# A change to a kernel

A Trainium2 kernel in raw Bass for eight cores. Each change is traced through the code before it is run; then its result is given, and at the end why.

## The inputs

From the reference program:

~~~python
kernel_name = 'mk_recurrent_d1_jaxref_1024_19e06c'
def setup_inputs(seed: int = 0):
    np.random.seed(seed)
    _w = jnp.asarray
    def _L0_attn_setup():
        import jax, jax.numpy as jnp
        import numpy as np
        EMBED_DIM = 1024
        NUM_HEADS = 16
        CONTEXT = 250
        MAX_PERIOD = 10000.0
        HEAD_DIM = EMBED_DIM // NUM_HEADS
        def _apply_rope(q, k):
            B, H, T, D = q.shape
            ds = jnp.arange(D // 2, dtype=jnp.float32)
            freqs = jnp.exp(ds * (-np.log(MAX_PERIOD) * 2.0 / D))
            ts = jnp.arange(T, dtype=jnp.float32)
            ang = ts[:, None] * freqs[None, :]
            cos = jnp.cos(ang)
            sin = jnp.sin(ang)
            def rot(x):
                xr = x.reshape(B, H, T, D // 2, 2)
                xa, xb = (xr[..., 0], xr[..., 1])
                ya = xa * cos - xb * sin
                yb = xa * sin + xb * cos
                return jnp.stack([ya, yb], axis=-1).reshape(B, H, T, D)
            return (rot(q), rot(k))
        key = jax.random.key(seed)
        k1, k2, k3 = jax.random.split(key, 3)
        B, T = (2, 2048)
        query = jax.random.normal(k1, (B, T, EMBED_DIM), jnp.float32)
        in_proj_w = jax.random.normal(k2, (3 * EMBED_DIM, EMBED_DIM), jnp.float32) * EMBED_DIM ** (-0.5)
        out_proj_w = jax.random.normal(k3, (EMBED_DIM, EMBED_DIM), jnp.float32) * EMBED_DIM ** (-0.5)
        return {'query': query, 'in_proj_w': in_proj_w, 'out_proj_w': out_proj_w}
    _L0_attn_in = _L0_attn_setup()
    def _L0_ffn_setup():
        import jax, jax.numpy as jnp
        import numpy as np
        import math
        D_IN = 1024
        FEATURES = (4096, 4096, 1024)
        BATCH, SEQ = (8, 2048)
        def _conn_dense(kernel_bool, x):
            w = jnp.where(kernel_bool, jnp.float32(1.0), jnp.float32(-1.0))
            return x @ w
        key = jax.random.key(seed)
        kx, kk0, kk1, kk2 = jax.random.split(key, 4)
        x = jax.random.normal(kx, (BATCH, SEQ, D_IN), dtype=jnp.float32)
        k0 = jax.random.randint(kk0, (2 * D_IN, FEATURES[0]), 0, 2).astype(jnp.bool_)
        k1 = jax.random.randint(kk1, (FEATURES[0], FEATURES[1]), 0, 2).astype(jnp.bool_)
        k2 = jax.random.randint(kk2, (FEATURES[1], FEATURES[2]), 0, 2).astype(jnp.bool_)
        s0 = jnp.asarray(1.0 / math.sqrt(2 * D_IN), dtype=jnp.float32)
        s1 = jnp.asarray(1.0 / math.sqrt(FEATURES[0]), dtype=jnp.float32)
        s2 = jnp.asarray(1.0 / math.sqrt(FEATURES[1]), dtype=jnp.float32)
        return {'x': x, 'k0': k0, 'k1': k1, 'k2': k2, 's0': s0, 's1': s1, 's2': s2}
    _L0_ffn_in = _L0_ffn_setup()
    _d = {
        "L0_attn_query": _L0_attn_in["query"],
        "L0_attn_in_proj_w": _L0_attn_in["in_proj_w"],
        "L0_attn_out_proj_w": _L0_attn_in["out_proj_w"],
        "L0_ffn_k0": _L0_ffn_in["k0"],
        "L0_ffn_k1": _L0_ffn_in["k1"],
        "L0_ffn_k2": _L0_ffn_in["k2"],
        "L0_ffn_s0": _L0_ffn_in["s0"],
        "L0_ffn_s1": _L0_ffn_in["s1"],
        "L0_ffn_s2": _L0_ffn_in["s2"],
    }
    _x0 = _d["L0_attn_query"]
    _d["L0_attn_query"] = jax.random.normal(jax.random.fold_in(jax.random.key(seed), 1), (8, 2048, 1024), dtype=_x0.dtype)
    del _x0
    return _d
~~~

## The kernel

This version passes the check below. Parts that the changes do not touch are left out, as marked.

~~~python
import numpy as np
import ml_dtypes
import concourse.bass as bass
import concourse.mybir as mybir
from concourse.bass_utils import run_bass_kernel_spmd
F32 = mybir.dt.float32
F16 = mybir.dt.float16
BF16 = mybir.dt.bfloat16
F8 = mybir.dt.float8e4
U8 = mybir.dt.uint8
U16 = mybir.dt.uint16
U32 = mybir.dt.uint32
AF = mybir.ActivationFunctionType
ALU = mybir.AluOpType
T_SEQ = 2048
DM = 1024
NB = 4
NR = 7
NSG = 8
WARM = 96
WARM_LN = 10
NEG_BIG = -1.0e30
H2_SCALE = 2.0 ** -9
# ... lines 24 to 29 stand in the diff
M1, M6, M2, M7, M5, M4, M3 = range(7)
HF = 16 * 256
F2_PRODUCTS = [("M1", (0, 2), True), ("M2", (0, 2), False), ("M6", (1, 4), True), ("M7", (1, 4), False),
               ("M4", (1, 4), False), ("M5", (3, 5), True), ("M3", (3, 5), False)]
F1_, F2_, F6_, F7_, F4_, F5_, F3_ = range(7)
OUT_PLAIN = [(0, 0), (1, 0), (2, 0), (3, 0), (0, 1), (1, 1), (2, 1), (3, 1)]
OUT_ORDER = [(0, 0), (1, 0), (2, 0), (3, 0), (2, 1), (3, 1), (0, 1), (1, 1)]
OP_BANK = [6, 7, 0, 2, 1, 4, 6, 7]
# ... lines 38 to 52 left out
def build_nc():
# ... lines 54 to 56 left out
    dk0a = nc.dram_tensor("k0a", [8, 128, 4096], U8, kind="ExternalInput")
# ... lines 58 to 65 left out
    dout = nc.dram_tensor("out", [T_SEQ, DM], F32, kind="ExternalOutput")
# ... lines 67 to 77 left out
    ring = [sbuf(f"ring{i}", [128, 4096], U8) for i in range(NR)]
# ... lines 79 to 100 left out
    gb = [sbuf(f"g{i}", [128, 512], F32) for i in range(2)]
    ob = [sbuf(f"ob{i}", [128, 512], F32) for i in range(4)]
    q1, u2, u3, c22, c21, c12 = gb + ob
# ... lines 104 to 108 left out
    s1, s2, s3, s4 = (at_h1(name, form, 0, [128, 4096], F16)
                      for name, form in (("s1", H11), ("s2", H21), ("s3", H22), ("s4", T4)))
    y1 = at_h1("y1", T2, 0, [128, 1024], F32)
    y2 = at_h1("y2", T2, 1, [128, 1024], F32)
# ... lines 113 to 119 left out
    fin = sbuf("fin", [128, 1], F32)
# ... lines 121 to 124 left out
    ps = [nc.alloc_psum_tensor(f"ps{i}", [128, 512], F32) for i in range(8)]
    def sem(name):
        return nc.alloc_semaphore(name)
    s_x = [sem(f"dma_x{i}") for i in range(5)]
# ... lines 129 to 132 left out
    s_R = [sem(f"dma_ring{i}") for i in range(NR)]
    s_RC = [sem(f"dma_ring_cast{i}") for i in range(NR)]
    s_st = [sem(f"dma_ring_store{i}") for i in range(NR)]
# ... lines 136 to 138 left out
    s_k0b = [sem(f"dma_k0b{i}") for i in range(4)]
    s_ob = [sem(f"dma_ob{i}") for i in range(4)]
    s_out = [sem(f"dma_out{i}") for i in range(4)]
# ... lines 142 to 150 left out
    p_op = sem("pe_outproj")
# ... lines 152 to 174 left out
    v_w1 = sem("dve_w1_forms")
# ... lines 176 to 182 left out
    p_f2 = sem("pe_f2_product")
    a_y1 = sem("act_f2_first")
    a_silu = sem("act_silu")
    v_S = sem("dve_h2_forms")
    v_y2 = sem("dve_f2_y2")
    v_y3 = sem("dve_f2_y3")
    v_f21 = sem("dve_f2_c21")
    v_f22 = sem("dve_f2_c22")
    v_f12 = sem("dve_f2_c12")
# ... lines 192 to 199 left out
    v_mul = sem("dve_prod")
    v_out = sem("dve_out")
# ... lines 202 to 208 left out
    def pf2(b, q, i):
        return 14 * (b - 1) + 2 * q + i + 1
    def w2_done(b, q, i):
        return 8 + 6 * (b - 1) + 2 * (F1_, F2_, F3_).index(q) + i + 1
    def out_order(b):
        return OUT_ORDER if b else OUT_PLAIN
    def pw(b, s, j):
        return 7 * (NSG * b + s) + j + 1
    def f0_tile(t):
        return t // 4 * 2 + t % 4 // 2 + t % 2 * 16
# ... lines 219 to 225 stand in the diff
            if g in (3, 7):
                entries += [(b, "v", g // 4 * 2), (b, "v", g // 4 * 2 + 1)]
        for s in range(NSG):
            if b == 0:
                entries += [(0, "A11", s), (0, "A21", s), (0, "A22", s), (0, "A12", s)]
            else:
                entries += [(b, "w1", 7 * s + j) for j in range(7)]
        if b == 0:
            for half in range(2):
                entries += [(b, "w2", 4 * half + kg) for kg in range(3)]
                entries += [(b, "wo", 2 * half), (b, "wo", 2 * half + 1), (b, "w2", 4 * half + 3)]
        else:
            entries += [(b, "g2", 2 * q + i) for q in (F1_, F2_, F6_) for i in range(2)]
            entries += [(b, "wo", 0), (b, "wo", 1)]
            entries += [(b, "g2", 2 * q + i) for q in (F7_, F4_, F5_) for i in range(2)]
            entries += [(b, "wo", 2), (b, "wo", 3)]
            entries += [(b, "g2", 2 * F3_ + i) for i in range(2)]
    at = {key: n for n, key in enumerate(entries)}
    def wp_index(kind, i):
        return {"qk": i if i < 4 else i + 2, "v": 4 + i if i < 2 else 8 + i, "wo": 12 + i}[kind]
    def cast(n):
        return entries[n][1] in ("qk", "v", "wo")
    def landed(n):
        before = [cast(m) for m in range(n % NR, n + 1, NR)]
        return (s_RC if cast(n) else s_R)[n % NR], 16 * before.count(cast(n))
    stored = ("k0a", "A11", "A21", "A22", "A12")
    n_stores = [0] * NR
    readers = []
    for n, (b, kind, i) in enumerate(entries):
        r = {
            "qk": lambda: [(p_qk, 16 * b + 2 * i + 2)],
            "v": lambda: [(p_v, 8 * b + 4 * (i // 2) + 4)],
            "wo": lambda: [(p_op, 8 * b + 4 * (i // 2) + 4)],
            "k0a": lambda: [(p_main, m0(0, 4 * i + 3) + 1)],
# ... lines 260 to 263 left out
            "A12": lambda: [(p_w1, pw(0, i, M2))],
            "w1": lambda: [(p_w1, pw(b, i // 7, i % 7))],
            "w2": lambda: [(p_kg, 3 * (i // 4) + i % 4 + 1)] if i % 4 < 3 else [(p_main, m2(i) + 1)],
            "g2": lambda: [(p_f2, pf2(b, i // 2, 1))],
        }[kind]()
        if b == 0 and kind in stored:
# ... lines 270 to 282 stand in the diff
                else:
                    yield kind, g
            if g in (3, 7):
                for tt in range(4):
                    yield "v", 4 * (g // 4) + tt
    def ln_tile(b, k, part):
        t, r = divmod(k - part, 4)
        return [4 * (b + 1) + t] if b + 1 < NB and r == 0 and t >= 0 else []
# ... lines 291 to 313 left out
    with nc.Block() as block:
        @block.sync
        def _(e):
            def load(n):
                b, kind, i = entries[n]
                if cast(n):
                    return
                if n >= NR:
                    for sem_, value in readers[n - NR]:
                        e.wait_ge(sem_, value)
                if kind == "g2" and b == 1 and i == 2 * F6_:
                    e.wait_ge(s_stT1, 32)
                    e.wait_ge(s_stT, 96)
                src = {
                    "g2": lambda: {F1_: dk2.ap()[i % 2], F2_: dk2.ap()[2 + i % 2], F3_: dk2.ap()[6 + i % 2],
                                   F5_: dw2.ap()[0, i % 2], F6_: dw2.ap()[1, i % 2], F7_: dw2.ap()[2, i % 2],
                                   F4_: dw2.ap()[3, i % 2]}[i // 2],
                    "k0a": lambda: dk0a.ap()[i], "w0": lambda: dw0.ap()[i],
                    "A11": lambda: dk1.ap()[i, 0], "A21": lambda: dk1.ap()[i, 1],
                    "A22": lambda: dk1.ap()[i, 2], "A12": lambda: dk1.ap()[i, 3],
                    "w1": lambda: dw1.ap()[i // 7, i % 7], "w2": lambda: dk2.ap()[i],
                }[kind]()
                e.dma_start(ring[n % NR][:], src).then_inc(s_R[n % NR], 16)
            def store(n):
                b, kind, i = entries[n]
                src = ring[n % NR][:]
                if kind == "k0a":
                    e.wait_ge(v_w0, 3 * i + 3)
                    e.dma_start(dw0.ap()[i], src).then_inc(s_st[n % NR], 16)
                elif kind == "A11":
                    e.wait_ge(v_w1, w1(i, W_A11))
                    e.dma_start(dw1.ap()[i, M1], src).then_inc(s_st[n % NR], 16)
                elif kind == "A22":
                    e.wait_ge(v_w1, w1(i, W_A22))
                    e.dma_start(dw1.ap()[i, M4], src).then_inc(s_st[n % NR], 16)
                elif kind == "A12":
                    e.wait_ge(v_w1, w1(i, W_A12))
                    e.dma_start(dw1.ap()[i, M2], src).then_inc(s_st[n % NR], 16)
                elif kind == "A21":
                    e.wait_ge(v_w1, w1(i, W_S3))
                    e.dma_start(dw1.ap()[i, M7], src).then_inc(s_st[n % NR], 16)
            def store_S1_S2(s):
                e.wait_ge(v_w1, w1(s, W_S1))
# ... lines 357 to 362 left out
            def store_rest(s):
                for kind in ("A21", "A22", "A12"):
                    store(at[0, kind, s])
                store_S4(s)
            def store_out(b, n0, n1):
                for n in range(n0, n1):
                    tt, half = out_order(b)[n]
                    e.wait_ge(v_out, 8 * b + n + 1)
                    rows = slice(b * 512 + tt * 128, b * 512 + (tt + 1) * 128)
                    e.dma_start(dout.ap()[rows, half * 512:half * 512 + 512], ob[tt][:]).then_inc(s_out[tt], 16)
# ... lines 373 to 390 left out
            def load_x(b, j):
                if j or b:
                    e.wait_ge(v_xn, 4 * (b + 1) + j)
                row = (b + 1) * 512 + j * 128
                e.dma_start(xb[:], dx.ap()[row:row + 128, :]).then_inc(s_x[4], 16)
            for t in range(4):
                e.dma_start(xb0[t][:], dx.ap()[t * 128:(t + 1) * 128, :]).then_inc(s_x[t], 16)
# ... lines 398 to 401 left out
            def load_k0b(g):
                if g >= 4:
                    e.wait_ge(v_w0, 3 * (g - 4) + 2)
                e.dma_start(k0b[g % 4][:], dk0b.ap()[g]).then_inc(s_k0b[g % 4], 16)
            for n, (b, kind, i) in enumerate(entries):
# ... lines 407 to 412 left out
                if kind == "A12" and i:
                    store(at[0, "A11", i - 1])
                    store_S1_S2(i - 1)
                if b == 0 and n >= LAG and kind in ("qk", "k0a", "v"):
                    store(n - LAG)
                if b == 0 and kind == "w2":
                    if i == 0:
                        store(at[0, "A11", NSG - 1])
                        store_S1_S2(NSG - 1)
                        store_rest(NSG - 1)
                if b == 1 and kind == "w0" and i == 0:
                    for k in range(NR):
# ... lines 425 to 429 left out
                if kind == "w1" and i % 14 == 7 and b + 1 < NB:
# ... lines 431 to 434 left out
                if kind == "k0a":
                    load_k0b(i)
                if kind == "k0a" and i == 0:
                    load_tables(0)
                if kind == "k0a" and i == 5:
# ... lines 440 to 442 left out
                if kind == "w0":
                    if i == 0:
                        load_tables(b)
                    if i == 1 and b > 1:
                        store_out(b - 1, 4, 6)
                    if i == 3:
                        store_out(b - 1, 6 if b > 1 else 4, 8)
                if kind == "w2" and i == 7:
                    store_out(0, 0, 4)
                if kind == "g2" and i == 2 * F5_ + 1:
# ... lines 453 to 461 stand in the diff
                b, kind, i = entries[n]
# ... lines 463 to 472 stand in the diff
                        load_cast(n)
                for half in range(2):
                    load_cast(at[b, "wo", 2 * half])
                    load_cast(at[b, "wo", 2 * half + 1])
                    for tt, _ in out_order(b)[4 * half:4 * half + 4]:
                        if half == 0 and b == 0:
                            e.wait_ge(p_kg, 2)
                        elif half == 0:
                            e.wait_ge(a_rl, 3 * NSG * (b + 1))
                            e.wait_ge(p_f2, pf2(b, F2_, 1))
                        else:
                            e.wait_ge(s_out[tt], 16 * (2 * b + half))
                        rows = slice(b * 512 + tt * 128, b * 512 + (tt + 1) * 128)
                        e.dma_start(ob[tt][:], dx.ap()[rows, half * 512:half * 512 + 512]).then_inc(s_ob[tt], 16)
        @block.tensor
        def _(e):
            bank_free = {}
            def wait_bank(bk):
                if bk in bank_free:
                    e.wait_ge(*bank_free[bk])
            def ln_transposes(t, bk):
                e.wait_ge(v_xn, t + 1)
                wait_bank(bk)
                for c in range(8):
                    ins = e.transpose(ps[bk][:].bitcast(F16)[:, c * 128:(c + 1) * 128],
                                      xr[t % 2][:, c * 128:(c + 1) * 128], ident[:])
                ins.then_inc(p_xT, 1)
                bank_free[bk] = (a_xT, t + 1)
            def scores(b, p):
                c, i = divmod(p, 4)
                n = 32 * b + p
                for hh in range(2):
                    bk = 2 + 2 * (n % 2) + hh
                    wait_bank(bk)
                    o = hh * 64
                    for buf, kcol, scol, w in key_parts(b, i):
                        ins = e.matmul(ps[bk][:, scol:scol + w],
# ... lines 510 to 512 left out
                    ins.then_inc(p_sc, 1)
                    bank_free[bk] = (v_ttr, 2 * n + hh + 1)
            def prob_transposes(b, p):
# ... lines 516 to 520 left out
                for hh in range(2):
                    for o in range(f, 384, 128):
                        ins = e.transpose(ps[6][:].bitcast(F16)[:, hh * 384 + o:hh * 384 + o + 128],
                                          Pb[n % 2][:, hh * 384 + o:hh * 384 + o + 128], ident[:])
                ins.then_inc(p_pt, 1)
                bank_free[6] = (a_pt, n + 1)
            def attend(b, p):
# ... lines 528 to 535 left out
                for o in range(f, 384, 128):
                    kt = 4 * b + i - 2 + o // 128
                    for hh in range(2):
                        h = 2 * c + hh
                        ins = e.matmul(ps[7][hh * 64:hh * 64 + 64, i * 128:(i + 1) * 128],
# ... lines 541 to 543 left out
                ins.then_inc(p_av, 1)
                if i == 3:
                    bank_free[7] = (a_av, 8 * b + c + 1)
            def outproj(b, n):
                tt, half = out_order(b)[n]
                bk = OP_BANK[n] if b else 4 + tt
                if n % 4 == 0:
                    e.wait_ge(a_av, 8 * b + 8)
                    e.wait_ge(*landed(at[b, "wo", 2 * half]))
                    e.wait_ge(*landed(at[b, "wo", 2 * half + 1]))
                wait_bank(bk)
                for c in range(8):
                    w = ring[at[b, "wo", 2 * half + c // 4] % NR][:].bitcast(BF16)
                    ins = e.matmul(ps[bk][:], aT[:, c * 512 + tt * 128:c * 512 + tt * 128 + 128],
                                   w[:, c % 4 * 512:c % 4 * 512 + 512], start=c == 0, stop=c == 7)
                ins.then_inc(p_op, 1)
                bank_free[bk] = (v_mul, 8 * b + n + 1)
            def third_layer_0(b):
                for half in range(2):
                    for kg in range(4):
                        j = 4 * half + kg
                        e.wait_ge(v_w2, j + 1)
                        if half == 0 and kg < 2:
                            done = 4 * kg + 4
                            e.wait_ge(a_c11, done)
                            e.wait_ge(a_rl, 3 * done)
                        w = ring[at[0, "w2", j] % NR][:].bitcast(F8)
                        for tt in range(4):
                            if kg == 0:
                                wait_bank(tt)
                            for kc in range(8):
                                k = 8 * kg + kc
                                ins = e.matmul(ps[tt][:], h2[:, k * 512 + tt * 128:k * 512 + tt * 128 + 128],
                                               w[:, kc * 512:kc * 512 + 512], start=k == 0, stop=k == 31)
                            if kg == 3:
                                ins.then_inc(p_main, 1)
                                bank_free[tt] = (a_main, m2(4 * half + tt) + 1)
                            elif tt == 3:
                                ins.then_inc(p_kg, 1)
                        if half == 0 and kg == 1:
                            for p in range(28, 32):
                                attend(0, p)
                        if kg == 2:
                            for tt in range(4):
                                outproj(0, 4 * half + tt)
            def third_layer(b):
                for q, (name, banks, opens) in enumerate(F2_PRODUCTS):
                    for i in range(2):
                        n2 = 2 * (b - 1) + i
                        bk = banks[i]
                        if q in (F1_, F2_, F3_):
                            e.wait_ge(v_w2, w2_done(b, q, 1))
                        elif i == 0:
                            e.wait_ge(*landed(at[b, "g2", 2 * q]))
                            e.wait_ge(*landed(at[b, "g2", 2 * q + 1]))
                        if opens:
                            wait_bank(bk)
                        if q == F1_:
                            e.wait_ge(a_c11, NSG * (b + 1))
                        elif q == F2_:
                            e.wait_ge(a_y1, n2 + 1)
                            e.wait_ge(a_rl, 3 * NSG * (b + 1) - 1)
                            bank_free[bk] = (a_silu, 8 * (b - 1) + i + 1)
                        elif q == F6_:
                            e.wait_ge(v_S, 4 * (b - 1) + 2)
                        elif q == F7_:
                            e.wait_ge(v_S, 4 * (b - 1) + 3)
                            e.wait_ge(v_y2, n2 + 1)
                        elif q == F4_:
                            e.wait_ge(v_y3, n2 + 1)
                            bank_free[bk] = (v_f21, n2 + 1)
                        elif q == F3_:
                            e.wait_ge(v_S, 4 * (b - 1) + 4)
                            e.wait_ge(v_f22, n2 + 1)
                            bank_free[bk] = (v_f12, n2 + 1)
                        for kc in range(16):
                            w = ring[at[b, "g2", 2 * q + kc // 8] % NR][:].bitcast(F8)
                            col = kc * 256 + i * 128
                            if q == F1_:
                                lhs = h2[:, kc * 512 + i * 128:kc * 512 + i * 128 + 128]
                            elif q == F2_:
                                lhs = h2[:, (16 + kc) * 512 + i * 128:(16 + kc) * 512 + i * 128 + 128]
                            elif q == F4_:
                                lhs = h2[:, (16 + kc) * 512 + 256 + i * 128:(16 + kc) * 512 + 256 + i * 128 + 128]
                            else:
                                lhs = {F6_: s2, F7_: s3, F5_: s1, F3_: s4}[q][:, col:col + 128]
                            ins = e.matmul(ps[bk][:], lhs, w[:, kc % 8 * 512:kc % 8 * 512 + 512],
                                           start=opens and kc == 0, stop=kc == 15, skip_group_check=not opens)
                        ins.then_inc(p_f2, 1)
# ... lines 633 to 642 left out
            for i in range(WARM):
                e.transpose(ps[7][:].bitcast(F16)[:, 0:128], ident[:], ident[:])
            for t in range(4):
                ln_transposes(t, t)
                for i in range(WARM_LN):
                    e.transpose(ps[7][:].bitcast(F16)[:, 0:128], ident[:], ident[:])
            for b in range(NB):
# ... lines 650 to 654 left out
                for kind, j in phase_a(b):
                    if kind == "f":
                        bk = j % 3
                        wait_bank(bk)
                        n = at[b, "w0" if b else "k0a", j // 4]
# ... lines 660 to 664 left out
                        w = ring[n % NR][:].bitcast(F8)
                        for kc in range(8):
                            col = (j % 4 * 8 + kc) * 128
                            ins = e.matmul(ps[bk][:], w[:, col:col + 128], xn[:, kc * 512:kc * 512 + 512],
                                           start=kc == 0, stop=kc == 7)
                        ins.then_inc(p_main, 1)
                        bank_free[bk] = (a_main, m0(b, j) + 1)
                    elif kind == "v":
                        half, tt = divmod(j, 4)
                        bk = 6 + tt % 2
                        wait_bank(bk)
                        if tt == 0:
                            e.wait_ge(*landed(at[b, "v", 2 * half]))
                            e.wait_ge(*landed(at[b, "v", 2 * half + 1]))
                        for kc in range(8):
                            w = ring[at[b, "v", 2 * half + kc // 4] % NR][:].bitcast(BF16)
                            ins = e.matmul(ps[bk][:], xn[:, kc * 512 + tt * 128:kc * 512 + tt * 128 + 128],
                                           w[:, kc % 4 * 512:kc % 4 * 512 + 512], start=kc == 0, stop=kc == 7)
                        ins.then_inc(p_v, 1)
                        bank_free[bk] = (a_v, 8 * b + j + 1)
                    else:
                        isk = kind == "k"
                        bk = 4 + isk
                        wait_bank(bk)
# ... lines 689 to 692 left out
                        for kc in range(8):
                            col = (isk * 8 + kc) * 128
                            ins = e.matmul(ps[bk][:], w[:, col:col + 128],
                                           xn[:, kc * 512:kc * 512 + 512], start=kc == 0, stop=kc == 7)
                        ins.then_inc(p_qk, 1)
                        bank_free[bk] = (v_rope, 16 * b + 2 * j + isk + 1)
                e.wait_ge(v_rope, 16 * b + 16)
                for s in range(NSG):
                    n1 = NSG * b + s
                    for q in range(224):
                        j, ab, kc = q // 32, q % 32 // 16, q % 16
                        name, which, opens, form = PRODUCTS[j]
                        bk = f1_bank(s, which)
# ... lines 706 to 716 left out
                        if ab == 0 and kc == 0:
# ... lines 718 to 721 left out
                            elif j == M1:
                                e.wait_ge(v_w1, w1(s, W_A11))
# ... lines 724 to 727 left out
                            elif j == M2:
                                e.wait_ge(v_w1, w1(s, W_A12))
                                w = ring[at[0, "A12", s] % NR][:].bitcast(F8)
                            elif j == M7:
                                e.wait_ge(v_w1, w1(s, W_S3))
                                w = ring[at[0, "A21", s] % NR][:].bitcast(F8)
                            elif j == M5:
                                e.wait_ge(v_w1, w1(s, W_S1))
                                w = wS1[s % 2][:].bitcast(F8)
                            elif j == M4:
                                e.wait_ge(v_w1, w1(s, W_A22))
# ... lines 739 to 764 left out
                        ins = e.matmul(ps[bk][:, ab * 256:ab * 256 + 256],
# ... lines 766 to 769 left out
                        if ab == 1 and kc == 15:
                            ins.then_inc(p_w1, 1)
# ... lines 772 to 775 left out
        def _(e):
            def ln_inv(t):
# ... lines 778 to 781 left out
                e.activation(lnst[:, o + 15:o + 16], lnst[:, o + 14:o + 15], AF.Exp, scale=-0.5).then_inc(a_inv, 1)
# ... lines 783 to 801 left out
            def f1_q1(b, s):
# ... lines 803 to 806 left out
                elif b:
                    e.wait_ge(v_out, 8 * b)
                e.copy(q1[:], ps[f1_bank(s, 0)][:]).then_inc(a_q1, 1)
            def f1_c11(b, s):
                e.wait_ge(p_w1, pw(b, s, M2))
                e.activation(h2_half(s, 0, 0), pair(ps[f1_bank(s, 0)]), AF.Relu, scale=sg[:, 1:2]).then_inc(a_c11, 1)
            def f1_relu(b, s, which, ready, kh, nh):
                e.wait_ge(ready, NSG * b + s + 1)
                e.activation(h2_half(s, kh, nh), pair(which), AF.Relu, scale=sg[:, 1:2]).then_inc(a_rl, 1)
            def exps(b, p):
# ... lines 817 to 820 left out
                for hh in range(2):
                    e.wait_ge(v_ttr, 2 * n + hh + 1)
                    cs = slice(hh * 384 + f, hh * 384 + 384)
                    col = 2 * (n % 2) + hh
                    e.activation(Pb[n % 2][:, cs], Tb[n % 2][:, cs], AF.Exp, bias=mng[:, col:col + 1], scale=-1.0,
                                 accum_out=sums[:, col:col + 1]).then_inc(a_exp, 1)
            def normalise(b, p):
# ... lines 828 to 831 left out
                e.activation(pr, pr, AF.Copy, scale=rec[:, 2 * (n % 2):2 * (n % 2) + 1]).then_inc(a_p, 1)
            def form_S2(s, half):
                cols = slice(2048 * half, 2048 * half + 2048)
                e.wait_ge(v_w1, w1(s, W_Y))
# ... lines 836 to 840 left out
            def form_S4(s, half):
                z = wS4[s % 2][:, 2048 * half:2048 * half + 2048]
                e.wait_ge(v_w1, w1(s, W_Z))
                e.activation(z.bitcast(F8), z, AF.Copy, bias=-4.0, scale=2.0, saturate=False).then_inc(a_S4, 1)
# ... lines 845 to 861 left out
            def av_evict(b, c):
                e.wait_ge(p_av, 32 * b + 4 * c + 4)
                e.copy(aT[:, c * 512:(c + 1) * 512], ps[7][:]).then_inc(a_av, 1)
# ... lines 865 to 871 left out
            for b in range(NB):
                for kind, j in phase_a(b):
                    if kind == "f":
# ... lines 875 to 880 left out
                        e.activation(dst, pair(ps[j % 3]), AF.Relu, scale=sg[:, 0:1]).then_inc(a_main, 1)
                    elif kind == "v":
                        half, tt = divmod(j, 4)
# ... lines 884 to 887 left out
                        e.copy(vv[b % 2][:, tt * 1024 + half * 512:tt * 1024 + half * 512 + 512],
                               ps[6 + tt % 2][:]).then_inc(a_v, 1)
# ... lines 890 to 935 left out
                f1_relu(b, NSG - 1, c12, v_c12, 0, 1)
                if b:
                    for i in range(2):
                        cols = slice(512 * i, 512 * i + 512)
                        e.wait_ge(p_f2, pf2(b, F1_, i))
# ... lines 941 to 947 stand in the diff
                            e.wait_ge(v_w3, 7 * i + 3)
                            e.activation(wU[i][:].bitcast(F8), wQ[i][:], AF.Copy, bias=-3.0, scale=2.0,
                                         saturate=False).then_inc(a_T2, 1)
                        for i in range(2):
                            e.wait_ge(v_w3, 2 * i + 16)
                            e.activation(wQ[i][:].bitcast(F8), wQ[i][:], AF.Copy, bias=-4.0, scale=2.0,
# ... lines 954 to 958 left out
                    if b == 0:
                        src = ps[n % 4][:]
                        e.wait_ge(p_main, m2(n) + 1)
                    elif n < 2:
                        src = ps[F2_PRODUCTS[F2_][1][n]][:]
                        e.wait_ge(p_f2, pf2(b, F2_, n))
# ... lines 965 to 967 left out
                    elif n < 6:
                        src = y3[:, cols]
                        e.wait_ge(v_f22, n2 + 1)
                    else:
                        src = y2[:, cols]
                        e.wait_ge(v_f12, n2 + 1)
# ... lines 974 to 979 stand in the diff
            def ln_stat(t, buf, dma, count):
                o = 16 * (t % 2)
                e.wait_ge(dma, count)
                if t >= 2:
                    e.wait_ge(a_inv, t - 1)
# ... lines 985 to 1000 left out
            def conv0(g):
                n = at[0, "k0a", g]
                ka, kb = ring[n % NR], k0b[g % 4]
                e.wait_ge(s_k0b[g % 4], 16 * (g // 4 + 1))
                e.tensor_scalar(kb[:].bitcast(U32), kb[:].bitcast(U32), 0x01010101, None,
                                op0=ALU.bitwise_xor).then_inc(v_w0, 1)
                e.wait_ge(*landed(n))
                e.wait_ge(v_w0, 3 * g + 1)
                e.tensor_add(ka[:].bitcast(U16), ka[:].bitcast(U16), kb[:].bitcast(U16)).then_inc(v_w0, 1)
                e.wait_ge(v_w0, 3 * g + 2)
                e.tensor_scalar(ka[:].bitcast(U32), ka[:].bitcast(U32), 6, 0xC0C0C0C0, op0=ALU.logical_shift_left,
                                op1=ALU.bitwise_xor).then_inc(v_w0, 1)
            def w1_step(s, step):
                a, c, d, b = (ring[at[0, k, s] % NR][:] for k in ("A11", "A21", "A22", "A12"))
# ... lines 1015 to 1022 left out
                if step == W_X1:
                    e.wait_ge(*landed(at[0, "A21", s]))
                    e.wait_ge(*landed(at[0, "A22", s]))
                    if s >= 2:
                        e.wait_ge(p_w1, pw(0, s - 2, M5))
                        e.wait_ge(s_stS1[s % 2], 16 * (s // 2))
                    ins = add(x1, c, d)
                elif step == W_NA:
                    e.wait_ge(*landed(at[0, "A11", s]))
                    if s >= 2:
                        e.wait_ge(p_w1, pw(0, s - 2, M3))
# ... lines 1034 to 1040 stand in the diff
                    ins = bits(x1, 6, 0xC0C0C0C0)
                elif step == W_NC:
                    e.wait_ge(v_w1, w1(s, W_X1))
                    ins = bits(c, 0, 0x01010101)
                elif step == W_X3:
                    e.wait_ge(v_w1, w1(s, W_NC))
                    ins = add(c, a, c)
                elif step == W_S3:
                    e.wait_ge(v_w1, w1(s, W_X3))
                    ins = bits(c, 6, 0xC0C0C0C0)
                elif step == W_A11:
                    e.wait_ge(v_w1, w1(s, W_X3))
                    ins = bits(a, 7, 0xB8B8B8B8)
                elif step == W_A22:
                    ins = bits(d, 7, 0xB8B8B8B8)
                elif step == W_NY:
                    e.wait_ge(a_S2, 2 * s + 2)
                    ins = bits(y, 0, 0x03030303)
                elif step == W_Z:
                    e.wait_ge(*landed(at[0, "A12", s]))
                    e.wait_ge(v_w1, w1(s, W_NY))
                    ins = add(y, y, b)
                else:
                    e.wait_ge(v_w1, w1(s, W_Z))
                    ins = bits(b, 7, 0xB8B8B8B8)
                ins.then_inc(v_w1, 1)
            def weight_steps(s, *steps):
                for step in steps:
                    w1_step(s, step)
            def row_max(b, p):
# ... lines 1071 to 1074 left out
                for hh in range(2):
                    col = 2 * (n % 2) + hh
                    e.wait_ge(p_sc, 2 * n + hh + 1)
                    e.tensor_tensor_reduce(Tb[n % 2][:, hh * 384 + f:hh * 384 + 384],
                                           ps[2 + 2 * (n % 2) + hh][:, f:384], mask[:, f:384], scale=-0.125,
                                           scalar=3.0e38, op0=ALU.add, op1=ALU.min,
                                           accum_out=mng[:, col:col + 1]).then_inc(v_ttr, 1)
# ... lines 1082 to 1093 left out
            def conv2(kind, b, j):
                n = at[b, kind, j]
                w = ring[n % NR][:].bitcast(U32)
# ... lines 1097 to 1132 left out
            def h2_forms(b, *forms):
# ... lines 1134 to 1137 left out
                for form in forms:
# ... lines 1139 to 1142 left out
                    elif form == 2:
                        e.wait_ge(v_S, 4 * (b - 1) + 1)
                        e.tensor_sub(f(s2), f(s1), a(0, 0)).then_inc(v_S, 1)
                    elif form == 3:
                        e.tensor_sub(f(s3), a(0, 0), a(0, 1)).then_inc(v_S, 1)
# ... lines 1148 to 1159 stand in the diff
                if b:
                    e.wait_ge(a_silu, 8 * (b - 1) + n + 1)
                else:
                    e.wait_ge(a_main, m2(n) + 1)
                e.wait_ge(p_op, gn + 1)
                s = ps[OP_BANK[n] if b else 4 + tt]
                e.tensor_mul(gb[n % 2][:], gb[n % 2][:], s[:]).then_inc(v_mul, 1)
                e.wait_ge(s_ob[tt], 16 * (2 * b + half + 1))
                e.wait_ge(v_mul, gn + 1)
                e.tensor_add(ob[tt][:], gb[n % 2][:], ob[tt][:]).then_inc(v_out, 1)
# ... lines 1170 to 1182 left out
            def f1_u2(b, s):
# ... lines 1184 to 1186 left out
                e.tensor_add(u2[:], ps[f1_bank(s, 1)][:], q1[:]).then_inc(v_u2, 1)
            def f1_u3(b, s):
                e.wait_ge(p_w1, pw(b, s, M7))
                e.tensor_add(u3[:], ps[f1_bank(s, 1)][:], q1[:]).then_inc(v_u3, 1)
            def f1_c22(b, s):
# ... lines 1192 to 1196 left out
                e.tensor_add(c22[:], ps[f1_bank(s, 0)][:], u3[:]).then_inc(v_c22, 1)
            def f1_c21(b, s):
# ... lines 1199 to 1202 left out
                e.tensor_add(c21[:], ps[f1_bank(s, 1)][:], q1[:]).then_inc(v_c21, 1)
            def f1_c12(b, s):
# ... lines 1205 to 1208 left out
                e.tensor_add(c12[:], ps[f1_bank(s, 0)][:], u2[:]).then_inc(v_c12, 1)
            def rope(b, g, isk, own):
                n = 16 * b + 2 * g + isk
                dst = kT[b % 2] if isk else qT
                bank = ps[4 + isk]
# ... lines 1214 to 1217 left out
                e.stream_shuffle(sw[:], bank[:], swmask).then_inc(v_own, 1)
                e.tensor_mul(tr[:], bank[:], cosb[:]).then_inc(v_own, 1)
# ... lines 1220 to 1222 left out
                e.tensor_add(dst[:, g * 512:(g + 1) * 512], tr[:], sw[:]).then_inc(v_rope, 1)
                return own + 3
            e.memset(eps[:], 1e-5).then_inc(v_own, 1)
            own += 1
            own = ln_stat(0, xb0[0], s_x[0], 16)
            for t in range(1, 4):
# ... lines 1229 to 1234 stand in the diff
            e.wait_ge(v_own, own)
            e.tensor_scalar_add(sg[:], sg[:], -1.0).then_inc(v_own, 1)
            own += 1
            e.wait_ge(v_own, own)
            e.tensor_mul(sab[:], sg[:], sc[:]).then_inc(v_own, 1)
            own += 1
            e.wait_ge(v_own, own)
            e.tensor_scalar(fin[:], sc[:, 2:3], sab[:, 1:2], sab[:, 0:1], op0=ALU.mult, op1=ALU.mult).then_inc(v_own, 1)
            own += 1
            e.wait_ge(v_own, own)
            e.tensor_scalar_mul(fin[:], fin[:], 8.0 / H2_SCALE).then_inc(v_own, 1)
            own += 1
# ... lines 1247 to 1253 stand in the diff
                    for k in (0, 1):
                        e.wait_ge(s_stS1[k], 16 * 4)
# ... lines 1256 to 1267 stand in the diff
                    w1_step(0, W_A22)
                    e.wait_ge(s_mask, 16)
                else:
                    for tt in range(4):
                        e.wait_ge(s_out[tt], 16 * 2 * b)
                for k in range(16):
# ... lines 1274 to 1279 left out
                        f1_u3(b, s)
                    for p in (2 * k, 2 * k + 1):
                        normalise(b, p)
                    for t in ln_tile(b, k, 2):
                        ln_norm(t, xb)
                    if b == 0 and s == 0 and k == 0:
# ... lines 1286 to 1301 stand in the diff
                    for t in ln_tile(b, k, 1):
                        own = ln_stat(t, xb, s_x[4], 16 * (t - 3))
                if b == 0:
                    conv2("w2", 0, 0)
                    conv2("w2", 0, 1)
# ... lines 1307 to 1309 left out
                    for n in range(8):
                        if n == 4:
                            w2_sums()
                        output(0, n)
                else:
                    conv2("g2", b, 2 * F1_)
                    conv2("g2", b, 2 * F1_ + 1)
                    f1_c12(b, NSG - 1)
                    conv2("g2", b, 2 * F2_)
                    conv2("g2", b, 2 * F2_ + 1)
                    h2_forms(b, 1, 2, 3)
                    f2_sum(b, y2, F6_, y1, a_y1, v_y2)
                    h2_forms(b, 4)
                    output(b, 0)
                    output(b, 1)
                    f2_sum(b, y3, F7_, y1, a_y1, v_y3)
                    f2_sum(b, y1, F4_, y1, a_y1, v_f21)
                    output(b, 2)
                    output(b, 3)
                    f2_sum(b, y3, F5_, y3, v_y3, v_f22)
                    conv2("g2", b, 2 * F3_)
# ... lines 1331 to 1339 stand in the diff
          L0_ffn_k0, L0_ffn_k1, L0_ffn_k2, L0_ffn_s0, L0_ffn_s1, L0_ffn_s2):
    x = np.ascontiguousarray(np.asarray(L0_attn_query, np.float32))
    win = np.asarray(L0_attn_in_proj_w, np.float32)
    wout = np.asarray(L0_attn_out_proj_w, np.float32)
    wqk = win[:2048].reshape(2, 8, 128, 8, 128).transpose(1, 4, 0, 3, 2).reshape(8, 128, 2048)
# ... lines 1345 to 1358 left out
    shared = dict(wp=wp, k0a=k0_layout(k0[:1024]), k0b=k0_layout(k0[1024:]), k1=k1, k2=k2,
# ... lines 1360 to 1373 left out
~~~

## The check

Each version is built for the chip and then run in the instruction-level simulator with its race detector on. The run must end, and the outputs must be finite and agree with the reference within bounds. A version can fail by a data race, a semaphore race, a deadlock, NaN or inf, wrong values, a read of memory that it has not written, or a refusal by the build. The simulator fills memory that was never written with NaN and refuses most reads of bytes that still belong to an earlier tile.

## Change 1, to the kernel above

~~~diff
--- before.py
+++ after.py
@@ -24,6 +24,7 @@
 QK_SPLIT = "q k f f f f".split()
 QK_MIXED = "f f q f f k".split()
 QK_LAST = "f q k f f f".split()
+QK_FIRST = ["f f f f q k".split(), "f f q f f k".split()]
 H11, T1, H21, H22, T2, T3, T4 = range(7)
 PRODUCTS = [("M1", 0, True, H11), ("M6", 1, True, T2), ("M2", 0, False, H21), ("M7", 1, False, T3),
             ("M5", 0, True, T1), ("M4", 1, False, T4), ("M3", 0, False, H22)]
@@ -219,7 +220,9 @@
     entries = []
     for b in range(NB):
         for g in range(8):
-            if b == 0:
+            if b == 0 and g < 2:
+                entries += [(0, "k0a", g), (0, "qk", g)]
+            elif b == 0:
                 entries += [(0, "qk", g), (0, "k0a", g)]
             else:
                 entries += [(b, "w0", g), (b, "qk", g)]
@@ -270,13 +273,13 @@
             n_stores[n % NR] += 1
             r.append((s_st[n % NR], 16 * n_stores[n % NR]))
         readers.append(r)
-    (W_X1, W_NA, W_Y, W_S1, W_NC, W_X3, W_S3, W_A11, W_A22, W_NY, W_Z, W_A12) = range(12)
+    (W_NA, W_X1, W_Y, W_NC, W_X3, W_A11, W_S1, W_S3, W_A22, W_NY, W_Z, W_A12) = range(12)
     def w1(s, step):
         return 12 * s + step + 1
     def phase_a(b):
         for g in range(8):
             t = 4 * g
-            for kind in QK_SPLIT if b == 0 else QK_LAST if g == 7 else QK_MIXED:
+            for kind in (QK_FIRST + 6 * [QK_SPLIT])[g] if b == 0 else QK_LAST if g == 7 else QK_MIXED:
                 if kind == "f":
                     yield "f", t
                     t += 1
@@ -453,9 +456,15 @@
                     store_out(b, 0, 2)
                 if kind == "g2" and i == 2 * F3_ + 1:
                     store_out(b, 2, 4)
-            store_out(NB - 1, 4, 8)
-            for tt in range(4):
-                e.wait_ge(s_out[tt], 16 * 2 * NB)
+            store_out(NB - 1, 4, 7)
+            tt = OUT_ORDER[7][0]
+            for h in range(2):
+                e.wait_ge(v_out, 8 * NB + h)
+                row, col = (NB - 1) * 512 + tt * 128, 512 + 256 * h
+                e.dma_start(dout.ap()[row:row + 128, col:col + 256],
+                            ob[tt][:, 256 * h:256 * h + 256]).then_inc(s_out[tt], 16)
+            for t in range(4):
+                e.wait_ge(s_out[t], 16 * (2 * NB + (t == tt)))
         @block.gpsimd
         def _(e):
             def load_cast(n):
@@ -463,10 +472,9 @@
                 if n >= NR:
                     for sem_, value in readers[n - NR]:
                         e.wait_ge(sem_, value)
-                elif i:
-                    e.wait_ge(s_k0b[i - 1], 16)
+                else:
+                    e.wait_ge(s_k0b[i if i < 2 else i - 1], 16)
                 e.dma_start(ring[n % NR][:].bitcast(BF16), dwp.ap()[wp_index(kind, i)]).then_inc(s_RC[n % NR], 16)
-            e.wait_ge(s_x[0], 16)
             for b in range(NB):
                 for n in range(at[b, "qk", 0], at[b, "v", 3] + 1):
                     if cast(n):
@@ -941,7 +949,7 @@
                         e.copy(y1[:, cols], ps[F2_PRODUCTS[F1_][1][i]][:]).then_inc(a_y1, 1)
                 else:
                     av_evict(b, 7)
-                for n in range(8):
+                for n in range(7 if b == NB - 1 else 8):
                     gn = 8 * b + n
                     if b == 0 and n == 4:
                         for i in range(2):
@@ -974,6 +982,11 @@
                     if gn >= 2:
                         e.wait_ge(v_out, gn - 1)
                     e.activation(gb[n % 2][:], src, AF.Silu, scale=fin[:]).then_inc(a_silu if b else a_main, 1)
+            e.wait_ge(v_out, 8 * NB - 2)
+            for h in range(2):
+                e.wait_ge(v_f12, 2 * (NB - 1) + h)
+                e.activation(gb[1][:, 256 * h:256 * h + 256], y2[:, 512 + 256 * h:768 + 256 * h], AF.Silu,
+                             scale=fin[:]).then_inc(a_silu, 1)
         @block.vector
         def _(e):
             own = 0
@@ -1034,7 +1047,7 @@
                         e.wait_ge(s_stS4[s % 2], 16 * (s // 2))
                     ins = e.tensor_scalar(y.bitcast(U32), a.bitcast(U32), 0x01010101, None, op0=ALU.bitwise_xor)
                 elif step == W_Y:
-                    e.wait_ge(v_w1, w1(s, W_NA))
+                    e.wait_ge(v_w1, w1(s, W_X1))
                     ins = add(y, y, x1)
                 elif step == W_S1:
                     e.wait_ge(v_w1, w1(s, W_Y))
@@ -1148,12 +1161,27 @@
                     else:
                         e.wait_ge(v_S, 4 * (b - 1) + 2)
                         e.tensor_sub(f(s4), a(1, 0), f(s2)).then_inc(v_S, 1)
-            def f2_sum(b, out, q, other, ready, done):
-                for i in range(2):
+            def f2_sum(b, out, q, other, ready, done, tiles=(0, 1)):
+                for i in tiles:
                     cols = slice(512 * i, 512 * i + 512)
                     e.wait_ge(p_f2, pf2(b, q, i))
                     e.wait_ge(ready, 2 * (b - 1) + i + 1)
                     e.tensor_add(out[:, cols], ps[F2_PRODUCTS[q][1][i]][:], other[:, cols]).then_inc(done, 1)
+            def last_output():
+                bank, tt = F2_PRODUCTS[F3_][1][1], OUT_ORDER[7][0]
+                e.wait_ge(p_f2, pf2(NB - 1, F3_, 1))
+                for h in range(2):
+                    e.tensor_add(y2[:, 512 + 256 * h:768 + 256 * h], ps[bank][:, 256 * h:256 * h + 256],
+                                 y2[:, 512 + 256 * h:768 + 256 * h]).then_inc(v_f12, 1)
+                e.wait_ge(p_op, 8 * NB)
+                e.wait_ge(s_ob[tt], 16 * 2 * NB)
+                for h in range(2):
+                    g = gb[1][:, 256 * h:256 * h + 256]
+                    o = ob[tt][:, 256 * h:256 * h + 256]
+                    e.wait_ge(a_silu, 8 * (NB - 1) + h)
+                    e.tensor_mul(g, g, ps[OP_BANK[7]][:, 256 * h:256 * h + 256]).then_inc(v_mul, 1)
+                    e.wait_ge(v_mul, 8 * NB + h)
+                    e.tensor_add(o, g, o).then_inc(v_out, 1)
             def output(b, n):
                 tt, half = out_order(b)[n]
                 gn = 8 * b + n
@@ -1229,6 +1257,7 @@
                 own = ln_stat(t, xb0[t], s_x[t], 16)
                 ln_norm(t - 1, xb0[t - 1])
             ln_norm(3, xb0[3])
+            conv0(0)
             e.wait_ge(s_sc, 16)
             e.tensor_scalar(sg[:], sc[:], 0.0, 2.0, op0=ALU.is_ge, op1=ALU.mult).then_inc(v_own, 1)
             own += 1
@@ -1247,7 +1276,7 @@
             e.wait_ge(v_own, own)
             e.tensor_scalar_mul(sg[:, 0:1], sg[:, 0:1], 0.5).then_inc(v_scal, 1)
             e.tensor_scalar_mul(sg[:, 1:2], sg[:, 1:2], H2_SCALE).then_inc(v_scal, 1)
-            conv0(0)
+            conv0(1)
             for b in range(NB):
                 e.wait_ge(s_tab, 32 * (b + 1))
                 if b == 1:
@@ -1256,12 +1285,12 @@
                 for kind, j in phase_a(b):
                     if kind in "qk":
                         own = rope(b, j, int(kind == "k"), own)
-                        if kind == "k" and b == 0 and j < 7:
+                        if b == 0 and (kind == "q" and j == 1 or kind == "k" and 2 <= j < 7):
                             conv0(j + 1)
                         if kind == "k" and j:
                             h1_forms(b, j - 1)
                 if b == 0:
-                    for step in (W_X1, W_NA, W_Y, W_S1, W_NC, W_X3, W_S3, W_A11):
+                    for step in (W_NA, W_X1, W_Y, W_NC, W_X3, W_A11, W_S1, W_S3):
                         w1_step(0, step)
                 h1_forms(b, 7)
                 if b == 0:
@@ -1286,16 +1315,16 @@
                         weight_steps(0, W_NY, W_Z, W_A12)
                     if k % 2 == 0:
                         if b == 0 and s + 1 < NSG:
-                            weight_steps(s + 1, W_X1, W_NA, W_Y)
+                            weight_steps(s + 1, W_NA, W_X1, W_Y)
                         f1_u2(b, s)
                         if b == 0 and s + 1 < NSG:
-                            weight_steps(s + 1, W_S1, W_NC)
+                            weight_steps(s + 1, W_NC, W_X3)
                     else:
                         if b == 0 and s + 1 < NSG:
-                            weight_steps(s + 1, W_X3, W_S3)
+                            weight_steps(s + 1, W_A11, W_S1)
                         f1_c22(b, s)
                         if b == 0 and s + 1 < NSG:
-                            weight_steps(s + 1, W_A11, W_A22)
+                            weight_steps(s + 1, W_S3, W_A22)
                         f1_c21(b, s)
                         if b == 0 and s + 1 < NSG:
                             weight_steps(s + 1, W_NY, W_Z, W_A12)
@@ -1331,9 +1360,14 @@
                     conv2("g2", b, 2 * F3_ + 1)
                     output(b, 4)
                     output(b, 5)
-                    f2_sum(b, y2, F3_, y2, v_y2, v_f12)
-                    output(b, 6)
-                    output(b, 7)
+                    if b < NB - 1:
+                        f2_sum(b, y2, F3_, y2, v_y2, v_f12)
+                        output(b, 6)
+                        output(b, 7)
+                    else:
+                        f2_sum(b, y2, F3_, y2, v_y2, v_f12, (0,))
+                        output(b, 6)
+                        last_output()
     mybir.codegen_inst_isa_subclasses(nc)
     return nc
 def _prep(L0_attn_query, L0_attn_in_proj_w, L0_attn_out_proj_w,
~~~

### Trace

**Step 1. The hunks.**
- `QK_FIRST` is a new order for groups 0 and 1 of `phase_a(0)`.
- `entries` puts k0a before qk for g<2, so ring slots shift.
- The W_ names are renumbered, so `w1()` values on `v_w1` change.
- `phase_a` picks `QK_FIRST`.
- The sync tail stores output 31 as two halves on `s_out[1]`.
- `load_cast` waits on other `s_k0b`, and the `s_x[0]` wait is gone.
- ACT's last batch stops at n=6; two half Silus write `gb[1]`.
- `W_Y` waits for `W_X1`.
- `f2_sum` gains `tiles`; `last_output` is new (banks 5 and 7, y2, gb[1], ob[1]).
- `conv0(0)` moves ahead of the sg work, `conv0(1)` takes its place, and later conv0 calls move.
- The w1 step call order changes, and so does the tail for b=NB-1.

**Step 2. Ring order.** The entries are now n=0 k0a0, 1 qk0, 2 k0a1, 3 qk1, 4 qk2, 5 k0a2, 6 qk3, 7 k0a3, 8 v0, 9 v1, 10 qk4, 11 k0a4. From n=4 on nothing moved. `at`, `landed`, `n_stores` and `readers` are all computed from `entries`. k0a slots are 0,2,5,0,4,6,1,3. Does the gpsimd loop skip anything? It starts at `at[b, "qk", 0]`=1, and the only entry below it, n=0, is not a cast.

**Step 3. gpsimd waits.** Casts below NR are qk0..3, waiting on s_k0b[0], [1], [1], [2] at 16. Sync issues `load_k0b(0)` at n=0, (1) at n=2 and (2) at n=5, with no wait of its own for g<4. A second increment of the same semaphore (g+4) waits `v_w0` at 3(g)+2, which conv0(g) reaches only after its own `s_k0b` wait, so 16 can be met by one DMA only. The dropped `s_x[0]` wait guarded no printed byte of the ring; DVE still waits `s_x[0]` itself in `ln_stat`.

**Step 4. Can sync, DVE and PE lock?** LAG's value and lines 407-412 are left out. k0a7 is n=17 and the last storing entry is n=19, so the printed stores reach k0a7 only with LAG at most 2; take 2. At n=2, `store(0)` needs v_w0≥3: conv0(0) needs load(0) and k0b(0), both issued at n=0, and DVE reaches it after `ln_norm(3)`. At n=4, `store(2)` needs v_w0≥6: conv0(1) sits before all ropes and needs n=2 and k0b(1), issued. At n=7, `store(5)` needs v_w0≥9: conv0(2) follows rope q1, which needs PE's f0–f3, q0, k0, f4, f5, q1, hence only k0a0, k0a1, qk0, qk1. None needs n=7. load(7) waits f3 and the store of slot 0, already issued. With LAG 1 the same store is met at n=6 and needs the same things. No cycle.

**Step 5. conv0 sequence.** Calls: 0 and 1 ahead; q with j=1 gives 2; k with j=2..6 gives 3..7. Each once, ascending, so `v_w0` 3g+1..3g+3 holds. PE needs conv0(2) at f8, after q2 and k2; DVE has it before rope k1. For conv0(3), after rope k2, PE needs only qk2 (n=4). Last, conv0(7) follows rope k6 while f28 comes after q7 and k7. That closes.

**Step 6. f before q at the start.** PE banks 0,1,2 were last written by `ln_transposes(t, t)`, with `bank_free` set to `a_xT`; `wait_bank` covers them. f3 takes bank 0 after a_main of f0. ACT's f eviction reads `sg[:, 0:1]`. Formerly conv0(0) ended after the `v_scal` increments, so f0 was late; now f0 may precede sg. ACT's wait stands in left-out lines (865-871 or 875-880). The `v_scal` semaphore has two increments meant for sg readers, but its wait is not visible; this stays a residual doubt. Whether PE's wait for xn (650-654) covers an f first is likewise unseen.

**Step 7. w1 renumbering.** Order: NA 1, X1 2, Y 3, NC 4, X3 5, A11 6, S1 7, S3 8, A22 9, NY 10, Z 11, A12 12. Calls for s=0: NA,X1,Y,NC,X3,A11,S1,S3, then A22, then NY,Z,A12. For s+1: NA,X1,Y | NC,X3 | A11,S1 | S3,A22 | NY,Z,A12. Both match the numbers, so each wait names the right increment.

**Step 8. Hazards of the w1 order.** The Trainium skill's Vector engine page says DRAIN does not make same-engine read-after-write safe, so each pair needs a semaphore. Y reads y (NA) and x1: its wait at 12s+2 covers both. NC rewrites c after waiting X1. X3 waits NC. A11 rewrites a after waiting X3; NA's read of a is older. S1 rewrites x1 after waiting Y. S3 waits X3. A22 rewrites d, read by X1, after X3's count was awaited. NA keeps its own buffer waits (`M3`, `s_stS4`), and X1 keeps `M5` and `s_stS1`, so swapping them loses none. `form_S2` still sees Y at 12s+3.

**Step 9. Does the later S1 block a queue?** Sync at A12(i) stores A11, S1 and S2 of i-1. S1(i-1) runs in the odd k of s=i-2, before `f1_c22`, and needs no load of A12(i-1) or A12(i); for i=1 it runs before the k loop. No cycle.

**Step 10. The last output, numbers.** OUT_ORDER[7]=(1,1), tt=1; F3 banks (3,5) give bank 5; OP_BANK[7]=7.
- v_f12: b=1,2 leave 4; `f2_sum` with `(0,)` makes 5; halves make 6 and 7. ACT n=6 waits 5; halves wait 6+h. Match.
- a_silu: n=6 makes 23, halves 24, 25; DVE waits 24+h. Match.
- v_mul: 31, then 32, 33; waits 32+h. v_out: 31, then 32, 33; sync waits 32+h. Match.
- s_out[1]: seven full stores plus two halves, 144 = 16·(8+1); the others 128. Only the full value is awaited.
- s_ob[1]: 128 = 16·8, its eighth load. p_op 32 is outproj(3,7).

**Step 11. Dropped v_y2 wait.** `last_output` reads y2[:,512:1024], written by F6 tile 1 (v_y2=6), yet DVE itself awaited only 5 just before. Is it ordered? PE at F7, i=1, runs `e.wait_ge(v_y2, n2 + 1)` with n2=5, so 6; F3 i=1's p_f2 increment comes later on PE, whose matmuls complete in program order, and `last_output` waits that. Ordered through PE.

**Step 12. Other accesses of the tail.** gb[1] was last used by output gn=29, and ACT waits v_out 30. ACT reads y2 columns 512–767 while DVE writes 768–1023: disjoint. ACT touches no PSUM here. Bank 5 is read after p_f2 and no printed OP_BANK is 3 or 5; bank 7 after p_op 32. Each tensor op has at most one PSUM input. Halves of ob[1] are stored after their own v_out value. ob[1]'s previous store was awaited by gpsimd (`s_out` 112) before the load.

**Step 13. Weighing.** No fault emerges in the printed lines. The riskiest access is y2's second tile without its own v_y2 wait, closed by PE's `e.wait_ge(v_y2, n2 + 1)`. The remaining doubt is the hidden sg wait on ACT; if it were missing, a data race would be met first. The forecast is a pass.

Verdict before the run: it passes the check (chance of passing: 85 in 100).

### Result

The version passed the check.

## Why change 1 passed

A near version failed with a data race:

~~~text
PsumBankConflict: PSUM bank conflict (core 0): DVE READ(ps5) and the earlier PE WRITE(ps5) both use PSUM bank 5, partitions 0-31, and nothing orders them: the earlier instruction is PE instruction #11544 and engine DVE is only synchronized with PE instructions through #11528.
Prior Instruction I-14205 :  PE Matmult out=[dt.float32@ps5_set+256:[[512, 128], [1, 256]]] in=[dt.float8e4@ring2_set+3840:[[4096, 128], [1, 256]], dt.float16@s4_86_set+3968:[[4096, 128], [1, 128]]] start_tensor_calc=False stop_tensor_calc=True tile_size=(128, 128) tile_position=(0, 0)  update:S[pe_f2_product]++1
[cut]
~~~

From that version to this one:

~~~diff
--- before.py
+++ after.py
@@ -595,20 +595,7 @@
                             for tt in range(4):
                                 outproj(0, 4 * half + tt)
-            def last_tile():
-                bk = F2_PRODUCTS[F3_][1][1]
-                for h in range(2):
-                    for kc in range(16):
-                        w = ring[at[NB - 1, "g2", 2 * F3_ + kc // 8] % NR][:].bitcast(F8)
-                        col = kc % 8 * 512 + 256 * h
-                        ins = e.matmul(ps[bk][:, 256 * h:256 * h + 256], s4[:, kc * 256 + 128:kc * 256 + 256],
-                                       w[:, col:col + 256], start=False, stop=kc == 15, skip_group_check=True)
-                    ins.then_inc(p_f2, 1)
             def third_layer(b):
                 for q, (name, banks, opens) in enumerate(F2_PRODUCTS):
                     for i in range(2):
-                        if b == NB - 1 and q == F3_ and i == 1:
-                            e.wait_ge(v_f22, 2 * (b - 1) + 2)
-                            last_tile()
-                            continue
                         n2 = 2 * (b - 1) + i
                         bk = banks[i]
@@ -1183,6 +1170,6 @@
             def last_output():
                 bank, tt = F2_PRODUCTS[F3_][1][1], OUT_ORDER[7][0]
+                e.wait_ge(p_f2, pf2(NB - 1, F3_, 1))
                 for h in range(2):
-                    e.wait_ge(p_f2, pf2(NB - 1, F3_, 1) + h)
                     e.tensor_add(y2[:, 512 + 256 * h:768 + 256 * h], ps[bank][:, 256 * h:256 * h + 256],
                                  y2[:, 512 + 256 * h:768 + 256 * h]).then_inc(v_f12, 1)
~~~

The place closest to breaking is PSUM bank 5. `last_output` splits the last tile into two column halves, but both lie in that one bank (`F2_PRODUCTS[F3_][1][1]` is 5). In this version `third_layer` writes the tile with 16 full-width matmuls and one `p_f2` increment, to pf2(3, F3_, 1) = 28 + 12 + 1 + 1 = 42. `e.wait_ge(p_f2, pf2(NB - 1, F3_, 1))` stands before the loop over `h`, so PE has finished with the bank before `last_output` first reads it (DVE's earlier read of bank 5, in the F5 sum, is ordered by `v_f22`).

In the near version `last_tile` ran 16 matmuls per half with an increment after each, and DVE waited for 42 + h. At 42 DVE read columns 0–255 while PE could still write columns 256–511. The message shows this: DVE is synchronised through #11528, and the conflicting write is #11544, sixteen instructions later, at `ps5_set+256`.

The deciding rule is from the skill page on PSUM: two engines must not be in one bank and quadrant at once, disjoint columns included. The message applies the same rule.

On a chip. No chip run of this version is shown, and a pass in the simulator leaves that open.

The trace in hindsight. The forecast was right. Step 12 decided it: "Bank 5 is read after p_f2". It is brief and does not say that a single increment covers both halves, which is the point the near version breaks; step 13 ranks y2 as the riskiest access instead, and that order through PE also holds (F7 with i = 1 waits for `v_y2` 6).

One phrase of step 1 is too wide: of the later `conv0` calls only `conv0(2)` moves (from rope k1 to rope q1), while `conv0(3)` to `conv0(7)` keep their places after ropes k2 to k6; step 5 lists the calls correctly. No other false step was found. Step 10's counts recompute: `a_silu` 23 then 24 and 25, `v_mul` and `v_out` 31 then 32 and 33, `s_out[1]` 144.

Step 4 rested on the unseen LAG, step 6 on unseen waits for `sg` and `xn`, and step 9 on the unseen relation of k to s. The pass settles these three in the simulator only.

To carry over. When a PSUM tile's last read is split into column halves to start earlier, check that the reader's first wait covers the producer's last matmul into that bank, since disjoint columns of one bank still conflict.
